# A change to a kernel

A Trainium2 kernel in Tile. Each change is traced through the code before it is run; then its result is given, and at the end why.

## The inputs

From the reference program:

~~~python
kernel_name = 'mk_macaron_d2_jaxref_r8_38b5b1'
~~~

The reference program's inputs, by name, type and shape:

~~~text
L0_attn_x: float32 [8, 256, 128]
L0_attn_w_q: float32 [128, 128]
L0_attn_w_k: float32 [128, 128]
L0_attn_w_v: float32 [128, 128]
L0_attn_w_o: float32 [128, 128]
L0_ffn_W_in: float32 [128, 128]
L0_ffn_in_norm_w: float32 [128]
L0_ffn_Wr: float32 [8, 128]
L0_ffn_expert_bias: float32 [8]
L0_ffn_Wg: float32 [8, 512, 128]
L0_ffn_Wu: float32 [8, 512, 128]
L0_ffn_Wd: float32 [8, 128, 512]
L0_ffn_enorm_w: float32 [8, 128]
L0_ffn_out_norm_w: float32 [128]
L0_ffn_W_out: float32 [128, 128]
L1_attn_W_uv: float32 [128, 256]
L1_attn_W_o: float32 [128, 128]
L1_attn_rpe_in_w: float32 [1, 32]
L1_attn_rpe_hid_w: float32 [3, 32, 32]
L1_attn_rpe_ln_g: float32 [3, 32]
L1_attn_rpe_ln_b: float32 [3, 32]
L1_attn_rpe_out_w: float32 [32, 128]
L1_attn_decay_gamma: float32 [128]
L1_ffn_W_r: float32 [128, 128]
L1_ffn_W_k: float32 [128, 128]
L1_ffn_W_v: float32 [128, 128]
L1_ffn_mu_r: float32 [128]
L1_ffn_mu_k: float32 [128]
~~~

## The kernel

This version passes the check below. Parts that the changes do not touch are left out, as marked.

~~~python
from contextlib import ExitStack
from functools import partial
import concourse.bass as bass
import concourse.tile as tile
from concourse import mybir
from concourse.bass import ts
from concourse.masks import make_identity
from concourse._compat import with_exitstack
F32 = mybir.dt.float32
AF = mybir.ActivationFunctionType
ALU = mybir.AluOpType
AX = mybir.AxisListType
PSUM = bass.MemoryType.PSUM
P = 128
B, S, D = 8, 256, 128
NCH = 4
TPC = 4
CT = TPC * P
H, HD = 16, 8
E, DFF = 8, 512
NFC = DFF // P
FEAT, LAYERS = 32, 3
RMS_EPS = 1.1920928955078125e-07
LN_EPS = 1e-05
GAMMA_LOW = 0.99
BIG = 1e30
I32 = mybir.dt.int32
NTOK = B * S
ROW = D + 1
TT = 256
NPAIR, NSING = 15, 9
NT = NPAIR + NSING
TURNS = [0, 1, 2, 15, 3, 4, 5, 16, 6, 7, 8, 17, 9, 10, 18, 11, 12, 19, 13, 14, 20]
MORE = [21, 22, 23]
REGION = NTOK + TT
HS_ROWS = E * REGION + 1
FAR = 1 << 20
EARLY = (0, 2), (2, 2), (4, 4), (8, 4), (12, 4)
LATE = (0, 4), (4, 4), (8, 4), (12, 2), (14, 2)
WALL = 3 * DFF + D
NEXT = (
    "01021030210201301201023003120021021"
    "21110203301231200230013112030301131"
    "12203211210230320131222233313133203"
    "01312022102303323210131130322323233"
)
TABLE = 2 * E + E * E + NSING * E + 2 * NT * E + NT + 3 * E
@with_exitstack
def macaron_kernel(ctx: ExitStack, tc: tile.TileContext, a: dict, out: bass.AP):
    nc = tc.nc
    const = ctx.enter_context(tc.tile_pool(name="const", bufs=1))
    resid = ctx.enter_context(tc.tile_pool(name="resid", bufs=1))
    norm = ctx.enter_context(tc.tile_pool(name="norm", bufs=2))
    small = ctx.enter_context(tc.tile_pool(name="small", bufs=4))
    xntp = ctx.enter_context(tc.tile_pool(name="xntp", bufs=4))
    banks = ctx.enter_context(ExitStack())
    psum = banks.enter_context(tc.tile_pool(name="psum", bufs=1, space=PSUM))
    turn = {"bank": 0, "pair": 0, "side": ("sa",)}
    def bank(name, tag=None):
        if tag is None or tag == "side":
            tags = ("sa", "sb", "px", "py", "pz") if tag is None else turn["side"]
            tag = tags[turn["bank"] % len(tags)]
            turn["bank"] += 1
        if tag[0] == "p":
            return bank_pair(name, tag)[:, 0, :]
        return psum.tile([P, 512], F32, tag=tag, name=name)
# ... lines 67 to 71 left out
    ident = const.tile([P, P], F32, tag="ident", name="ident")
    make_identity(nc, ident)
    ln_eps = const.tile([P, 1], F32, tag="ln_eps", name="ln_eps")
    nc.gpsimd.memset(ln_eps, LN_EPS)
    mhalf = const.tile([P, 1], F32, tag="mhalf", name="mhalf")
    nc.gpsimd.memset(mhalf, -0.5)
    rms_eps = const.tile([P, 1], F32, tag="rms_eps", name="rms_eps")
# ... lines 79 to 82 left out
    def load_x(c):
        nc.sync.dma_start(xs[c], x_src[:, ts(c, TPC), :])
    def pack(name, widths, rows=P):
        t = const.tile([rows, sum(widths)], F32, tag=name, name=name)
# ... lines 87 to 93 left out
    win, wr_t, inw, eb, tri, slot, base, order, tokid = pack(
        "pack1", [D, E, 1, E, P, 2, E, E, NCH * TPC * 2]
    )
    tokid = tokid.rearrange("p (t k) -> p t k", k=2).bitcast(I32)
    for c in range(1, NCH):
        load_x(c)
    ones = const.tile([P, P], F32, tag="ones", name="ones")
    nc.vector.memset(ones, 1.0)
    zero = const.tile([P, 2 * ROW], F32, tag="zero", name="zero")
    nc.vector.memset(zero, 0.0)
    warm = const.tile([P, 1], F32, tag="warm", name="warm")
# ... lines 105 to 107 left out
    hss = [tc.dram_tile([HS_ROWS, ROW], F32, name=f"hs{f}") for f in range(2)]
# ... lines 109 to 114 left out
    rpe_hid, rpe_out = pack("pack4", [LAYERS * FEAT, D], rows=FEAT)
# ... lines 116 to 121 left out
    om_r = const.tile([P, 1], F32, tag="om_r", name="om_r")
    om_k = const.tile([P, 1], F32, tag="om_k", name="om_k")
    def fold_mu():
        for dst, src in ((om_r, mu_r), (om_k, mu_k)):
            nc.vector.tensor_scalar(dst, src, -1.0, 1.0, ALU.mult, ALU.add)
    def power_of(out, base, exponent):
        tc.keep_in_program_order(nc.gpsimd.tensor_tensor(out, base, exponent, ALU.pow))
    def bc_last(ap, n):
        return ap.unsqueeze(len(ap.shape)).to_broadcast([*ap.shape, n])
    def inv_rms(src, dst, name, eps=rms_eps):
        n = src.shape[1]
        sq = norm.tile([P, n, D], F32, tag="sq", name=f"sq_{name}")
        nc.scalar.activation(sq, src, AF.Square)
        nc.vector.tensor_reduce(dst, sq, AX.X, ALU.add)
        nc.scalar.activation(dst, dst, AF.Sqrt, bias=eps, scale=1.0 / D)
        nc.vector.reciprocal(dst, dst)
# ... lines 138 to 142 left out
    tf = const.tile([P, 4, D], F32, tag="tf", name="tf")
    filt = const.tile([P, 2, D], F32, tag="filt", name="filt")
    rpe = ctx.enter_context(tc.tile_pool(name="rpe", bufs=2))
    def filter_pieces():
        st = {}
        def first():
# ... lines 149 to 151 left out
        def normed(l):
            h = st["h"]
            bs = rpe.tile([P, 2, 6], F32, tag="st", name=f"rpe_st{l}")
# ... lines 155 to 160 left out
            nc.vector.tensor_scalar(rs, mv[:, :, 1], LN_EPS, None, ALU.add)
            power_of(rs, rs, mhalf.to_broadcast([P, 2]))
            st["mv"], st["rs"] = mv, rs
        def scaled(l):
            h, mv, rs = st["h"], st["mv"], st["rs"]
            hn = rpe.tile([P, 2, FEAT], F32, tag="hn", name=f"rpe_hn{l}")
            for i in range(2):
                nc.vector.tensor_scalar(
                    hn[:, i, :], h[:, i, :], mv[:, i, 0:1], rs[:, i : i + 1], ALU.subtract, ALU.mult
                )
            row = [P, 2, FEAT]
            nc.vector.tensor_mul(hn, hn, rpe_g[:, l : l + 1, :].to_broadcast(row))
            nc.vector.tensor_add(hn, hn, rpe_b[:, l : l + 1, :].to_broadcast(row))
            st["hn"] = hn
        def turned(name):
            src = st["hn"]
            pt = bank(f"prpe_{name}", "sa")[0:FEAT, 0:S]
            for i in range(2):
                nc.tensor.transpose(pt[:, ts(i, P)], src[:, i, :], ident)
            st["ht"] = rpe.tile([FEAT, S], F32, tag="ht", name=f"rpe_ht_{name}")
            nc.vector.tensor_copy(st["ht"], pt)
        def hidden(l):
            ph = bank(f"prh{l}", "sa")[:, 0 : 2 * FEAT].rearrange("p (i f) -> p i f", i=2)
            for i in range(2):
                nc.tensor.matmul(ph[:, i, :], st["ht"][:, ts(i, P)], rpe_hid[:, l, :], start=True, stop=True)
# ... lines 186 to 188 left out
        def last():
            pp = bank("prt", "sa")[:, 0 : 2 * D].rearrange("p (i d) -> p i d", i=2)
            for i in range(2):
                nc.tensor.matmul(pp[:, i, :], st["ht"][:, ts(i, P)], rpe_out, start=True, stop=True)
            nc.vector.tensor_copy(filt, pp)
        pieces = [first]
# ... lines 195 to 202 left out
    def decay_pieces():
        st = {}
        def base_():
# ... lines 206 to 208 left out
            nc.vector.tensor_scalar(st["lg"], st["lg"], half, GAMMA_LOW + half, ALU.mult, ALU.add)
# ... lines 210 to 215 left out
        def transform():
            pf = bank("ptf", "sb").rearrange("p (q d) -> p q d", q=4)
            for q in range(4):
                for i in range(2):
                    nc.tensor.matmul(
                        pf[:, q, :], dft[:, i, ts(q, P)], filt[:, i, :], start=(i == 0), stop=(i == 1)
                    )
            nc.vector.tensor_copy(tf, pf)
        return [base_, power, transform]
    win_r = const.tile([P, D + E], F32, tag="win_r", name="win_r")
    wmean = const.tile([P, 1], F32, tag="wmean", name="wmean")
    nc.vector.tensor_reduce(wmean, win, AX.X, ALU.add)
    nc.vector.tensor_scalar(wmean, wmean, 1.0 / D, None, ALU.mult)
    nc.vector.tensor_scalar(win, win, wmean, None, ALU.subtract)
    wrn = const.tile([P, E], F32, tag="wrn", name="wrn")
    nc.vector.tensor_scalar(wrn, wr_t, inw, None, ALU.mult)
    pwr = bank("pwr", "sa")[:, 0 : D + E]
    nc.tensor.transpose(pwr[:, 0:D], win, ident)
    nc.tensor.matmul(pwr[:, D : D + E], win, wrn, start=True, stop=True)
    nc.scalar.copy(win_r, pwr)
    wout_o = const.tile([P, D], F32, tag="wout_o", name="wout_o")
    def fold_out():
        nc.vector.tensor_scalar(wout_o, wout_t, onw, 0.5, ALU.mult, ALU.mult)
    def cuts(*shapes):
        o = 0
        for *dims, n in shapes:
            k = n * dims[0] if dims else n
            ap = tabc[:, o : o + k]
            yield ap.rearrange("p (a b) -> p a b", b=n) if dims else ap
            o += k
    thr, upto, nth, tof, eof, tid, vals = cuts((2, E), (E, E), (NSING, E), (NT, E), (NT, E), (NT,), (3, E))
    hrows = [const.tile([P, TPC, 2, ROW], F32, tag=f"hrow{c}", name=f"hrow{c}") for c in range(NCH)]
    lsel = const.tile([P, NCH * TPC, 2], F32, tag="lsel", name="lsel")
    macc = const.tile([P, len(EARLY) + 1, E], F32, tag="macc", name="macc")
    nc.vector.memset(macc[:, 0, :], 0.0)
    def dispatch(f, i, parts, mp):
        t0, nt = parts[i]
        n = f"f{f}_{i}"
        st = {}
        paced = f == 1 and i < len(parts) - 2
        x = xs[t0 // TPC][:, t0 % TPC : t0 % TPC + nt, :]
        hrow = hrows[t0 // TPC][:, t0 % TPC : t0 % TPC + nt]
        slots = slice(t0, t0 + nt)
        def turned():
            pt = bank(f"pxt_{n}", "sa")
            for t in range(nt):
                nc.tensor.transpose(pt[:, ts(t, P)], x[:, t, :], ident)
            st["xt"] = xntp.tile([P, CT], F32, tag="xnt", name=f"xnt_{n}")
            nc.scalar.copy(st["xt"][:, 0 : nt * P], pt[:, 0 : nt * P])
            st["u"] = mp.tile([P, TPC, D + E], F32, tag="u", name=f"u_{n}")[:, 0:nt]
            st["ss"] = small.tile([P, nt], F32, tag="ss", name=f"ss_{n}")
        def measured():
            bs = small.tile([P, nt, 6], F32, tag="ast", name=f"ast_{n}")
            mv = small.tile([P, nt, 2], F32, tag="amv", name=f"amv_{n}")
            for t in range(nt):
                nc.vector.bn_stats(bs[:, t, :], x[:, t, :])
            for t in range(nt):
                nc.vector.bn_aggr(mv[:, t, :], bs[:, t, :])
            st["z"] = small.tile([P, nt], F32, tag="z", name=f"z_{n}")
            nc.vector.tensor_scalar(st["z"], mv[:, :, 1], RMS_EPS, RMS_EPS * LN_EPS, ALU.mult, ALU.add)
        def product(i):
            if 2 * i >= nt:
                return
            pp = bank(f"pin_{n}_{i}", "sa" if f else None)[:, 0 : 2 * (D + E)]
            pp = pp.rearrange("p (j d) -> p j d", j=2)
            for j in range(2):
                nc.tensor.matmul(
                    pp[:, j, :], st["xt"][:, ts(2 * i + j, P)], win_r, start=True, stop=True
                )
            u = st["u"][:, 2 * i : 2 * i + 2]
            nc.scalar.copy(u, pp)
            sq = norm.tile([P, 2, D], F32, tag="sq", name=f"sqin_{n}_{i}")
            for j in range(2):
                t = 2 * i + j
                nc.scalar.activation(
                    sq[:, j], u[:, j, 0:D], AF.Square, accum_out=st["ss"][:, t : t + 1]
                )
        def normed():
            ri = small.tile([P, nt], F32, tag="ri", name=f"ri_{n}")
            nc.vector.scalar_tensor_tensor(ri, st["ss"], 1.0 / D, st["z"], ALU.mult, ALU.add)
            if f == 0:
                nc.vector.tensor_copy(hrow[:, :, :, D].bitcast(I32), tokid[:, slots])
            if f == 0 or i >= len(parts) - 2:
                nc.scalar.activation(ri, ri, AF.Sqrt)
                nc.vector.reciprocal(ri, ri)
            else:
                power_of(ri, ri, mhalf.to_broadcast([P, nt]))
            st["ri"] = ri
        def logits():
            st["lg"] = small.tile([P, nt, E], F32, tag="lg", name=f"lg_{n}")
            nc.vector.tensor_mul(st["lg"], st["u"][:, :, D : D + E], bc_last(st["ri"], E))
        def scaled(ts_=range(nt)):
# ... lines 308 to 310 left out
        def choice(k):
# ... lines 312 to 320 left out
            nc.vector.tensor_tensor(eq, lb, bc_last(mx, E), ALU.is_equal)
            nc.vector.tensor_mul(eq, eq, order.unsqueeze(1).to_broadcast(sh))
            nc.vector.tensor_reduce(mx, eq, AX.X, ALU.max)
            nc.vector.tensor_tensor(one[:, :, k, :], eq, bc_last(mx, E), ALU.is_equal)
            if k == 0:
                nc.vector.scalar_tensor_tensor(lb, one[:, :, 0, :], -BIG, lb, ALU.mult, ALU.add)
# ... lines 327 to 329 left out
        def places():
            sh, sh2 = [P, nt, E], [P, nt, 2, E]
            one, mask = st["one"], st["mask"]
            pr = bank(f"prank_{n}", "sa" if f else "sb")[:, 0 : nt * E].rearrange("p (t e) -> p t e", t=nt)
# ... lines 334 to 342 left out
            nc.tensor.matmul(
                pr, ones, macc[:, i : i + 1, :].to_broadcast(sh), start=False, stop=True
            )
            cnt = small.tile([P, E], F32, tag="cnt", name=f"cnt_{n}")
            nc.vector.tensor_reduce(cnt, mask.rearrange("p t e -> p e t"), AX.X, ALU.add)
            nc.vector.tensor_add(macc[:, i + 1, :], macc[:, i, :], cnt)
            both = small.tile(sh2, F32, tag="both", name=f"both_{n}")
            nc.vector.tensor_mul(both, st["lg"].unsqueeze(2).to_broadcast(sh2), one)
            nc.vector.tensor_reduce(lsel[:, slots, :], both, AX.X, ALU.add)
            at = small.tile(sh, F32, tag="at_row", name=f"at_row_{n}")
            nc.vector.tensor_add(at, pr, base.unsqueeze(1).to_broadcast(sh))
            nc.vector.tensor_mul(both, at.unsqueeze(2).to_broadcast(sh2), one)
            pos = small.tile([P, nt, 2], F32, tag="pos", name=f"pos_{n}")
            nc.vector.tensor_reduce(pos, both, AX.X, ALU.add)
            st["posi"] = small.tile([P, nt, 2], I32, tag="posi", name=f"posi_{n}")
# ... lines 358 to 361 left out
        def rows(ts_=range(nt)):
            for t in ts_:
                if paced:
                    nc.vector.tensor_copy(st["posi"][:, t, :], st["pos"][:, t, :])
                for k in range(2):
                    ins = nc.gpsimd.indirect_dma_start(
                        out=hss[f],
                        out_offset=bass.IndirectOffsetOnAxis(ap=st["posi"][:, t, k : k + 1], axis=0),
                        in_=hrow[:, t, k, :],
                        in_offset=None,
                    )
                    tc.declare_no_dep(ins.ins, group=f"hs{f}", reason="rows of their own")
                    tc.add_to_no_dep_group(f"hs{f}", ins.ins)
                    tc.keep_in_program_order(ins)
        halves, choices = ([partial(p, i) for i in range(2)] for p in (product, choice))
        if f == 0:
            return turned, *halves, measured, both(normed, logits, scaled), *choices, places, rows
        return turned, *halves, measured, normed, logits, scaled, *choices, places, rows
    def table(f, parts, mp):
        def t_(shape, name, dt=F32):
            return mp.tile(shape, dt, tag=f"tab_{name}", name=f"tab_{name}_{f}", bufs=1)
        pc = bank(f"pcnt_{f}", "sb")[:, 0:E]
        nc.tensor.matmul(pc, ones, macc[:, len(parts), :], start=True, stop=True)
        cnt = t_([P, E], "cnt")
        nc.vector.tensor_copy(cnt, pc)
        if f == 0:
            first = t_([P, E], "first", I32)
            nc.vector.tensor_tensor(first, pc, base, ALU.add)
            zeros(first)
        sh2 = [P, 2, E, E]
        over = t_(sh2, "over")
        for k in range(2):
            nc.vector.tensor_tensor(
                over[:, k], bc_last(cnt, E), thr[:, k : k + 1, :].to_broadcast([P, E, E]), ALU.is_gt
            )
        num = t_([P, 2, E], "num")
        nc.vector.tensor_reduce(num, over, AX.X, ALU.add)
        nc.vector.tensor_sub(num[:, 1], num[:, 1], num[:, 0])
        for k in range(2):
            nc.vector.tensor_mul(over[:, k], num[:, k : k + 1, :].to_broadcast([P, E, E]), upto)
        cum = t_([P, 2, E], "cum")
        nc.vector.tensor_reduce(cum, over, AX.X, ALU.add)
        sh = [P, NT, E]
        room = t_([P, max(NT, 3 * NSING) * E], "room")
        le = room[:, 0 : NT * E].rearrange("p (t e) -> p t e", e=E)
        nc.vector.tensor_tensor(le, cum[:, 0:1, :].to_broadcast(sh), tof, ALU.is_le)
        has = t_([P, 3, NT], "has")
        et, j, valid = (has[:, k, :] for k in range(3))
        nc.vector.tensor_reduce(et, le, AX.X, ALU.add)
        nc.vector.tensor_mul(le, le, num[:, 0:1, :].to_broadcast(sh))
        nc.vector.tensor_reduce(j, le, AX.X, ALU.add)
        nc.vector.scalar_tensor_tensor(j, j, -float(TT), tid, ALU.mult, ALU.add)
        nc.vector.tensor_scalar(valid, et, float(E), None, ALU.is_lt)
        nc.vector.tensor_mul(has[:, 0:2, :], has[:, 0:2, :], has[:, 2:3, :].to_broadcast([P, 2, NT]))
        spare = t_([P, 1], "spare")
        nc.vector.tensor_scalar(spare, cum[:, 0, E - 1 : E], -float(NPAIR), 0.0, ALU.add, ALU.max)
        nc.vector.scalar_tensor_tensor(
            cum[:, 1, :], spare.to_broadcast([P, E]), 2.0, cum[:, 1, :], ALU.mult, ALU.add
        )
        odd = t_([P, NSING, E], "odd")
# ... lines 422 to 424 left out
        nc.vector.tensor_scalar(vals[:, 1, :], num[:, 0, :], float(TT), None, ALU.mult)
        own = room[:, 0 : 3 * NSING * E].rearrange("p (i k e) -> p i k e", k=3, e=E)
        for k in range(3):
            nc.vector.tensor_mul(own[:, :, k, :], odd, vals[:, k : k + 1, :].to_broadcast(sho))
        single = t_([P, NSING, 3], "single")
        nc.vector.tensor_reduce(single, own, AX.X, ALU.add)
        nc.vector.tensor_add(
            has[:, :, NPAIR:], has[:, :, NPAIR:], single.rearrange("p i k -> p k i")
        )
        tab = t_([P, 2, NT + 1], "tab", I32)
        nc.vector.tensor_copy(tab[:, 1, 0:NT], et)
        row = t_([P, NT], "row")
        nc.vector.scalar_tensor_tensor(row, et, float(REGION), j, ALU.mult, ALU.add)
        nc.vector.tensor_scalar(tab[:, 0, 0:NT], row, 1.0, None, ALU.add)
        nc.vector.tensor_tensor(le, bc_last(et, E), eof, ALU.is_equal)
        nc.vector.tensor_mul(le, le, cnt.unsqueeze(1).to_broadcast(sh))
        left = t_([P, NT], "left")
        nc.vector.tensor_reduce(left, le, AX.X, ALU.add)
        nc.vector.tensor_mul(left, left, valid)
        nc.vector.tensor_sub(left, left, j)
        free = t_([P, NT, 2], "free")
        nc.vector.tensor_tensor(free, bc_last(left, 2), slot.unsqueeze(1).to_broadcast([P, NT, 2]), ALU.is_le)
        far = t_([P, 2, NT, 2], "far", I32)
        nc.vector.tensor_scalar(far[:, 0], free, -float(FAR - 1), float(FAR - 1), ALU.mult, ALU.add)
        nc.vector.tensor_scalar(far[:, 1], free, float(FAR), None, ALU.mult)
        nc.vector.tensor_copy(tab[:, 0, NT:], cum[:, 1, E - 1 : E])
        return tab, far
    def zeros(first):
        for e in range(E):
            queue = (nc.sync, nc.scalar)[e % 2]
            row = nc.values_load(
                first[0:1, e : e + 1], engines=[queue.engine], min_val=1, max_val=HS_ROWS - TT
            )
            ins = queue.dma_start(
                hss[0][bass.ds(row, TT), :].rearrange("(p r) w -> p (r w)", p=P), zero
            )
            tc.declare_no_dep(ins.ins, group="hs0", reason="rows of their own")
            tc.add_to_no_dep_group("hs0", ins.ins)
    def clear_rows(e, zeros_):
        row = 1 + e * REGION
        dst = hss[1][row : row + NTOK, :].rearrange("(p r) w -> p (r w)", p=P)
        nc.sync.dma_start(dst, zeros_)
    def weigh_up(f, mp):
        g = mp.tile([P, NCH * TPC, 2], F32, tag="gates", name=f"gates_{f}", bufs=1)
        mx = mp.tile([P, NCH * TPC], F32, tag="gmx", name=f"gmx_{f}", bufs=1)
        nc.vector.tensor_reduce(mx, lsel, AX.X, ALU.max)
        nc.vector.tensor_sub(g, lsel, bc_last(mx, 2))
        nc.scalar.activation(g, g, AF.Exp)
        nc.vector.tensor_reduce(mx, g, AX.X, ALU.add)
        nc.vector.reciprocal(mx, mx)
        nc.vector.tensor_mul(g, g, bc_last(mx, 2))
        return g
    def experts(f, tab, far, y2, mp, pieces):
        SP = mybir.EngineType.SP
        hst, w, ht, hg = {}, {}, {}, {}
        def blocks(t):
            return 2 if t < NPAIR else 1
        def fetch_weights(t):
            n = f"f{f}_{t}"
            e = nc.values_load(tab[0:1, 1, t : t + 1], engines=[SP], min_val=0, max_val=E - 1)
            w[t] = mp.tile([P, WALL], F32, tag="w", name=f"w_{n}", bufs=4)
            wall = a["wall"][bass.ds(e, 1), :, :].rearrange("o p f -> p (o f)")
            ends = (0, DFF, 2 * DFF, WALL) if f and t == TURNS[0] else (0, WALL)
            for o, end in zip(ends, ends[1:]):
                nc.sync.dma_start(w[t][:, o:end], wall[:, o:end])
        def fetch_rows(t):
            n, m = f"f{f}_{t}", blocks(t)
            row = nc.values_load(tab[0:1, 0, t : t + 1], engines=[SP], min_val=1, max_val=HS_ROWS - TT)
            hst[t] = mp.tile([P, 2, ROW], F32, tag="hst", name=f"hst_{n}", bufs=4)[:, 0:m]
            nc.sync.dma_start(hst[t], hss[f][bass.ds(row, m * P), :].rearrange("(s p) c -> p s c", p=P))
        def turn_rows(t):
            n, m = f"f{f}_{t}", blocks(t)
            pt = bank(f"pht_{n}", "sa")[:, 0 : m * P]
            for s in range(m):
                nc.tensor.transpose(pt[:, ts(s, P)], hst[t][:, s, 0:D], ident)
            ht[t] = mp.tile([P, TT], F32, tag="ht", name=f"ht_{n}", bufs=2)[:, 0 : m * P]
            nc.vector.tensor_scalar(ht[t], pt, inw, None, ALU.mult)
        def hidden(t, name, o):
            m = blocks(t)
            ph = bank_pair(f"{name}_f{f}_{t}")
            ph = (ph if m == 2 else ph[:, 0:1]).rearrange("p i (k t) -> p (i k) t", t=m * P)
            for k in range(NFC):
                nc.tensor.matmul(
                    ph[:, k, :], w[t][:, o + k * P : o + k * P + P], ht[t], start=True, stop=True
                )
            return ph
        def gate(t):
            pg = hidden(t, "pg", 0)
            sg = mp.tile([P, NFC, TT], F32, tag="sg", name=f"sg_f{f}_{t}", bufs=1)
            sg = sg[:, :, 0 : blocks(t) * P]
            nc.scalar.activation(sg, pg, AF.Silu)
            return sg
        def up(t, sg):
            pu = hidden(t, "pu", DFF)
            hg[t] = mp.tile([P, NFC, TT], F32, tag="hg", name=f"hg_f{f}_{t}", bufs=2)
            hg[t] = hg[t][:, :, 0 : blocks(t) * P]
            nc.vector.tensor_mul(hg[t], pu, sg)
        def down(t):
            n, m = f"f{f}_{t}", blocks(t)
            py = bank(f"py_{n}", "sb")[:, 0 : m * D].rearrange("p (s d) -> p s d", s=m)
            for s in range(m):
                for k in range(NFC):
                    nc.tensor.matmul(
                        py[:, s, :],
                        hg[t][:, k, ts(s, P)],
                        w[t][:, 2 * DFF + k * D : 2 * DFF + k * D + D],
                        start=(k == 0),
                        stop=(k == NFC - 1),
                    )
            yrow = mp.tile([P, 2, ROW], F32, tag="yrow", name=f"yrow_{n}", bufs=2)[:, 0:m]
            sq = mp.tile([P, 2, D], F32, tag="ysq", name=f"ysq_{n}", bufs=2)
            for s in range(m):
                nc.scalar.activation(sq[:, s], py[:, s], AF.Square, accum_out=yrow[:, s, D : D + 1])
            nc.vector.tensor_mul(
                yrow[:, :, 0:D], py, w[t][:, 3 * DFF : WALL].unsqueeze(1).to_broadcast([P, m, D])
            )
            idx = mp.tile([P, 2], I32, tag="idx", name=f"idx_{n}", bufs=3)[:, 0:m]
            nc.vector.tensor_tensor(
                idx, hst[t][:, :, D].bitcast(I32), far[:, 0, t, 0:m], ALU.bitwise_and
            )
            nc.vector.tensor_tensor(idx, idx, far[:, 1, t, 0:m], ALU.bitwise_or)
            for s in range(m):
                ins = nc.gpsimd.indirect_dma_start(
                    out=y2,
                    out_offset=bass.IndirectOffsetOnAxis(ap=idx[:, s : s + 1], axis=0),
                    in_=yrow[:, s, :],
                    in_offset=None,
                    bounds_check=2 * NTOK - 1,
                    oob_is_err=False,
                )
                tc.declare_no_dep(ins.ins, group=f"y2{f}", reason="rows of their own")
                tc.add_to_no_dep_group(f"y2{f}", ins.ins)
        def work(turns, pieces):
            n = len(turns)
            for t in turns[:3]:
                for fetch in (fetch_rows, fetch_weights) if f else (fetch_weights, fetch_rows):
                    fetch(t)
            turn_rows(turns[0])
            for i, t in enumerate(turns):
                sg = gate(t)
                if i + 1 < n:
                    turn_rows(turns[i + 1])
                up(t, sg)
                if i < len(pieces):
                    pieces[i]()
                if i > 0:
                    down(turns[i - 1])
                if i + 3 < n:
                    fetch_rows(turns[i + 3])
                    fetch_weights(turns[i + 3])
            down(turns[-1])
        work(TURNS, pieces)
        used = nc.values_load(tab[0:1, 0, NT : NT + 1], min_val=0, max_val=NSING)
        with tc.If(used > len(TURNS) - NPAIR):
            work(MORE, [])
    def combine(f, c, gates, y2, mp, work=None, half=None, tiles=(0, TPC), st=None):
        t0, nt = tiles
        n = f"f{f}_{c}_{t0}"
        here, own = slice(t0, t0 + nt), range(nt)
        st = {} if st is None else st
        def work_(tag, name):
            tag = {"A": "acc", "B": "at", "C": "sq"}[tag]
            return norm.tile([P, TPC, D], F32, tag=tag, name=f"{name}_{n}")
        work = work or work_
        half = half or (lambda tag, name: bank(f"{name}_{n}", "side"))
        my = {}
        def fetch():
            if "y" not in st:
                st["y"] = mp.tile([P, 2, TPC, ROW], F32, tag="y", name=f"y_{n}", bufs=4 if f else 2)
            for k in range(2):
                r = k * NTOK + c * CT + t0 * P
                src = y2[r : r + nt * P, :].rearrange("(t p) c -> p t c", p=P)
                nc.sync.dma_start(st["y"][:, k, here], src)
        def sums():
            my["cf"] = small.tile([P, 2, nt], F32, tag="cf", name=f"cf_{n}")
            y = st["y"][:, :, here, D]
            nc.vector.tensor_scalar(my["cf"], y, 1.0 / D, RMS_EPS, ALU.mult, ALU.add)
            power_of(my["cf"], my["cf"], mhalf.unsqueeze(2).to_broadcast([P, 2, nt]))
        def added():
            y, cf = st["y"][:, :, here], my["cf"]
            at = slice(c * TPC + t0, c * TPC + t0 + nt)
            nc.vector.tensor_mul(cf, cf, gates[:, at, :].rearrange("p t k -> p k t"))
            acc = work("A", "acc")
            for t in own:
                nc.scalar.activation(acc[:, t], y[:, 0, t, 0:D], AF.Copy, scale=cf[:, 0, t : t + 1])
            for t in own:
                nc.vector.scalar_tensor_tensor(
                    acc[:, t], y[:, 1, t, 0:D], cf[:, 1, t : t + 1], acc[:, t], ALU.mult, ALU.add
                )
            my["acc"] = acc
        def turned():
            acc = my["acc"]
            pt = half("a", "pan")
            for t in own:
                nc.tensor.transpose(pt[:, ts(t, P)], acc[:, t, :], ident)
            my["at"] = work("B", "at").rearrange("p t d -> p (t d)")
            nc.scalar.copy(my["at"][:, 0 : nt * P], pt[:, 0 : nt * P])
            my["ss"] = small.tile([P, nt], F32, tag="ss", name=f"oss_{n}")
            sq = work("C", "osq")
            for t in own:
                nc.scalar.activation(sq[:, t], acc[:, t], AF.Square, accum_out=my["ss"][:, t : t + 1])
        def produced():
            ri = small.tile([P, nt], F32, tag="ri", name=f"ori_{n}")
            nc.vector.tensor_scalar(ri, my["ss"], 1.0 / D, RMS_EPS, ALU.mult, ALU.add)
            power_of(ri, ri, mhalf.to_broadcast([P, nt]))
            pp = half("b", "pout").rearrange("p (t d) -> p t d", t=TPC)
            for t in own:
                nc.tensor.matmul(pp[:, t, :], my["at"][:, ts(t, P)], wout_o, start=True, stop=True)
            my["ri"], my["pp"] = ri, pp
        def update():
            x = xs[c][:, here]
            for t in own:
                nc.vector.scalar_tensor_tensor(
                    x[:, t], my["pp"][:, t], my["ri"][:, t : t + 1], x[:, t], ALU.mult, ALU.add
                )
        return fetch, sums, added, turned, produced, update
    def stagger(chunks, lag):
        n = len(chunks[0])
        for s in range(lag * (len(chunks) - 1) + n):
            for c, stages in enumerate(chunks):
                if 0 <= s - lag * c < n:
                    stages[s - lag * c]()
    def run_experts(f, parts, y2, gp, pieces):
        with tc.tile_pool(name=f"moe{f}", bufs=2, reuse_waits="tile") as mp:
            tab, far = table(f, parts, gp)
            gates = weigh_up(f, gp) if f else None
            experts(f, tab, far, y2, mp, pieces)
        return gates or weigh_up(f, gp)
    def heads(hp):
# ... lines 654 to 657 left out
        def constant_pieces():
            def lanes(t):
                tc.keep_in_program_order(nc.gpsimd.memset(t, 0.0))
                for gp in range(2):
                    col = (HD + 1) * gp + HD
                    ones_col = t[:, :, ts(gp, H // 2), col : col + 1]
                    tc.keep_in_program_order(nc.gpsimd.memset(ones_col, 1.0))
            def clear(t):
                tc.keep_in_program_order(nc.gpsimd.memset(t, 0.0))
            def ones_row(t):
                row = onehot.unsqueeze(2).to_broadcast([P, 4, CT])
                tc.keep_in_program_order(nc.gpsimd.tensor_copy(t, row))
# ... lines 670 to 674 left out
        def attention(mixing, leaving, filter_ends):
            scale = HD**-0.5
            with tc.tile_pool(name="at2", bufs=2, reuse_waits="tile") as a2:
                lns, normed, flat, qkc, osbs, ccs, cts, ess, tops = ({} for _ in range(9))
                def norm_sums(c, tiles=(0, TPC)):
                    t0, nt = tiles
                    st = small.tile([P, nt, 6], F32, tag="ast", name=f"ast_{c}_{t0}")
                    mv = small.tile([P, nt, 2], F32, tag="amv", name=f"amv_{c}_{t0}")
                    for t in range(nt):
                        nc.vector.bn_stats(st[:, t, :], xs[c][:, t0 + t, :])
                    for t in range(nt):
                        nc.vector.bn_aggr(mv[:, t, :], st[:, t, :])
                    rs = small.tile([P, nt], F32, tag="ars", name=f"ars_{c}_{t0}")
                    nc.vector.tensor_scalar(rs, mv[:, :, 1], LN_EPS, None, ALU.add)
                    power_of(rs, rs, mhalf.to_broadcast([P, nt]))
                    lns[c, t0] = mv, rs
                def norm_rows(c, tiles=(0, TPC)):
                    t0, nt = tiles
                    mv, rs = lns[c, t0]
                    off = small.tile([P, nt], F32, tag="off", name=f"off_{c}_{t0}")
                    nc.vector.scalar_tensor_tensor(off, mv[:, :, 0], -1.0, rs, ALU.mult, ALU.mult)
                    xn = norm.tile([P, TPC, D], F32, tag="xn", name=f"xn_a_{c}_{t0}")
                    for t in range(nt):
                        sc, b = rs[:, t : t + 1], off[:, t : t + 1]
                        x = xs[c][:, t0 + t, :]
                        if c == 1 and t % 2:
                            nc.vector.tensor_scalar(xn[:, t, :], x, sc, b, ALU.mult, ALU.add)
                        else:
                            nc.scalar.activation(xn[:, t, :], x, AF.Identity, bias=b, scale=sc)
                    normed[c, t0] = xn
                def turn_rows(c, tiles=(0, TPC)):
                    t0, nt = tiles
                    pt = bank(f"pxn_a_{c}_{t0}", "side")
                    for t in range(nt):
                        nc.tensor.transpose(pt[:, ts(t, P)], normed[c, t0][:, t, :], ident)
                    xt = xntp.tile([P, CT], F32, tag="xnt", name=f"xnt_a_{c}_{t0}")
                    nc.scalar.copy(xt[:, 0 : nt * P], pt[:, 0 : nt * P])
                    flat[c, t0] = xt
                def to_heads(c, tiles=(0, TPC), part=None):
                    t0, nt = tiles
                    m = nt * P
                    if part != 1:
                        qkc[c, t0] = a2.tile([P, 2, CT], F32, tag="qkc", name=f"qkc_{c}_{t0}")[:, :, 0:m]
                    which = slice(0, 2) if part is None else slice(part, part + 1)
                    pp = bank(f"pqk_{c}_{t0}_{part}", "side").rearrange("p (i s) -> p i s", s=m)
                    for i, w in enumerate((wq_t, wk_t)[which]):
                        nc.tensor.matmul(pp[:, i], w, flat[c, t0][:, 0:m], start=True, stop=True)
                    nc.scalar.copy(qkc[c, t0][:, which], pp)
                    if part == 0:
                        return
                    there = tc.dram_tile([P, 2, m], F32, name=f"heads{c}_{t0}")
                    nc.sync.dma_start(there, qkc[c, t0])
                    back = there.rearrange("(j g d) i s -> j d i g s", j=4, g=4)
                    for j in range(4):
                        nc.sync.dma_start(
                            qks[c % 2][32 * j : 32 * j + HD, :, :, t0 * P : t0 * P + m], back[j]
                        )
                def heads_of_first(g):
                    m = P - HD * g
                    pp = bank(f"pqk1_{g}", "side").rearrange("p (i s) -> p i s", i=2)
                    for i in range(2):
                        w = (wq_t, wk_t)[i][:, HD * g : P]
                        nc.tensor.matmul(pp[0:m, i, :], w, flat[0, 0][:, 0:S], start=True, stop=True)
                    nc.vector.tensor_scalar(
                        ks[0][0:m, g, 0:S], pp[0:m, 1, :], lanes8[0:m], onehot[0:m], ALU.mult, ALU.add
                    )
                    nc.scalar.activation(qs[0][0:m, g, 0:S], pp[0:m, 0, :], AF.Copy, scale=lanes8[0:m])
                def values(c, tiles=(0, TPC)):
                    t0, nt = tiles
                    pv = bank(f"pv_{c}_{t0}", "side").rearrange("p (t d) -> p t d", t=TPC)[:, 0:nt]
                    for t in range(nt):
                        nc.tensor.matmul(pv[:, t, :], flat[c, t0][:, ts(t, P)], wv_t, start=True, stop=True)
                    pv = pv.rearrange("p t (h d) -> p t h d", h=H)
                    for gp in range(2):
                        col, h = (HD + 1) * gp, ts(gp, H // 2)
                        nc.scalar.copy(vs[c % 2][:, t0 : t0 + nt, h, col : col + HD], pv[:, :, h, :])
                def turn_back(b):
                    pt = bank(f"pot_{b}", "sa")
                    for i in range(2):
                        for g2 in range(2):
                            nc.tensor.transpose(pt[:, ts(2 * i + g2, P)], osbs[b][:, g2, ts(i, P)], ident)
                    pt = pt.rearrange("p (n e) -> p n e", e=32)
                    pt = pt[:, :, 0 : 2 * (HD + 1)].rearrange("p n (k d) -> p n k d", k=2)
                    ccs[b] = a2.tile([P, H, 2, HD], F32, tag="cc", name=f"cc_{b}")
                    rc = small.tile([P, H, 2], F32, tag="rc", name=f"rc_{b}")
                    nc.vector.reciprocal(rc, pt[:, :, :, HD])
                    nc.vector.tensor_mul(ccs[b], pt[:, :, :, 0:HD], bc_last(rc, HD))
                def turn_heads(b):
                    pc = bank(f"pcc_{b}", "sa")[:, 0:S]
                    for i in range(2):
                        rows = ccs[b][:, ts(i, H // 2)].rearrange("p n k d -> p (n k d)")
                        nc.tensor.transpose(pc[:, ts(i, P)], rows, ident)
                    cts[b] = a2.tile([P, S], F32, tag="ct", name=f"ct_{b}")
                    nc.scalar.copy(cts[b], pc)
                def out_heads(b):
                    pp = bank(f"pwo_{b}", "sa")[:, 0:S].rearrange("p (i d) -> p i d", i=2)
                    for i in range(2):
                        nc.tensor.matmul(pp[:, i, :], cts[b][:, ts(i, P)], wo_t, start=True, stop=True)
                    x = xs[b // 2][:, (b % 2) * 2 : (b % 2) * 2 + 2, :]
                    nc.vector.tensor_add(x, pp, x)
# ... lines 775 to 815 left out
                def turn_top(s):
                    b, g, c, col = place(s)
                    pt = bank_pair(f"pmt_{s}", "py")[:, 0, 0:S]
                    for i in range(2):
                        nc.tensor.transpose(
                            pt[:, ts(i, P)],
                            ms[b % 2][:, i, ts(g, 4), :].rearrange("p h d -> p (h d)"),
                            ident,
                        )
                    qa = a2.tile([P, S], F32, tag="qa", name=f"qa_{s}")
                    nc.vector.tensor_add(qa, pt, qs[c][:, g, col : col + S])
                    tops[s] = qa
                def power(s, jp, sc):
                    es = a2.tile([P, 2, 2, S], F32, tag="es", name=f"es_{s}_{jp}", bufs=4)
                    nc.scalar.activation(es, sc, AF.Exp, scale=scale)
                    ess[s, jp] = es
                def average(s):
                    b, g, c, _ = place(s)
                    if g == 0:
                        average.po = bank(f"po_{b}", "sb").rearrange("p (g s) -> p g s", g=2)
                    po = average.po[:, g // 2, :]
                    for i in range(2):
                        for j in range(4):
                            nc.tensor.matmul(
                                po[32 * j : 32 * j + 32, :],
                                vs[c][:, (b % 2) * 2 + i, (g % 2) * (H // 2) + (g // 2) * 4 + j, :],
                                ess[s, j // 2][:, j % 2, i, :],
                                start=(g % 2 == 0 and i == 0),
                                stop=(g % 2 == 1 and i == 1),
                            )
                    if g == 3:
                        osbs[b] = a2.tile([P, 2, S], F32, tag="osb", name=f"osb_{b}")
                        nc.scalar.copy(osbs[b], average.po)
                last = 4 * B
                places_ = {(s, h): [] for s in range(last + 8) for h in "ab"}
                def at(s, h, *pieces):
                    places_[s, h] += pieces
                blank = a2.tile([P, NTOK // P * ROW], F32, tag="blank", name="blank", bufs=1)
                at(4, "b", lambda: tc.keep_in_program_order(nc.gpsimd.memset(blank, 0.0)))
                for e, s in enumerate((6, 7, 8, 9, 15, 16, 17, 18)):
                    at(s, "b", partial(clear_rows, e, blank))
                seqs = (0, 2), (2, 2)
                seq1 = [partial(f, 0, seqs[1]) for f in (norm_sums, norm_rows, turn_rows, to_heads, values)]
                at(0, "a", partial(heads_of_first, 1))
                at(0, "b", seq1[2], partial(heads_of_first, 2))
                at(1, "a", seq1[3], partial(values, 0, seqs[0]))
                at(1, "b", partial(heads_of_first, 3))
                for n in range(1, NCH):
                    sums, added, turned, produced, update = mixing[n + 1]
                    o = 8 * n - 8
                    if n == 1:
                        at(0, "b", sums)
                        at(1, "b", added)
                        o += 1
                    else:
                        at(o - 1, "b", sums)
                        at(o, "b", added)
# ... lines 873 to 899 left out
                turned, half0, half1, measured, normed_, logits, scaled, *choices, places, rows = leaving[0]
# ... lines 901 to 910 left out
                for i in range(TPC):
                    at(25 + i, "b", partial(rows, [i]))
                turned, half0, half1, measured, normed_, logits, scaled, *choices, places, rows = leaving[1]
# ... lines 914 to 922 left out
                for i in range(TPC):
                    at(29 + i, "b", partial(rows, [i]))
                turned, half0, half1, measured, normed_, logits, scaled, *choices, places, rows = leaving[2]
# ... lines 926 to 934 left out
                at(32, "b", places, partial(rows, [0]))
                at(33, "a", partial(rows, [1]))
                at(33, "b", partial(rows, [2]))
                rest = partial(rows, [3])
                turned, half0, half1, measured, normed_, logits, scaled, *choices, places, rows = leaving[3]
# ... lines 940 to 943 left out
                at(
# ... lines 945 to 959 left out
                    rows,
# ... lines 961 to 970 left out
                first, second = ([*mixing[i]] for i in range(2))
                first += [partial(f, 0, seqs[0]) for f in (norm_sums, norm_rows, turn_rows)]
                first.append(partial(heads_of_first, 0))
                second += seq1[:2]
                lag = 2
                for i, step in enumerate(first):
# ... lines 977 to 1012 left out
    def tail(gates, y2):
        with (
            tc.tile_pool(name="work", bufs=1, reuse_waits="tile") as wp,
            tc.tile_pool(name="banks", bufs=1, space=PSUM, reuse_waits="tile") as bp,
        ):
# ... lines 1018 to 1023 left out
            def normed(c, n):
                st = {}
                def sums():
# ... lines 1027 to 1034 left out
                    nc.vector.tensor_scalar(rs, mv[:, :, 1], LN_EPS, None, ALU.add)
                    power_of(rs, rs, mhalf.to_broadcast([P, TPC]))
                    st["mv"], st["rs"] = mv, rs
                def rows():
                    off = small.tile([P, TPC], F32, tag="off", name=f"off_{n}_{c}")
                    nc.vector.scalar_tensor_tensor(
                        off, st["mv"][:, :, 0], -1.0, st["rs"], ALU.mult, ALU.mult
# ... lines 1042 to 1051 left out
                def turned():
                    st["pt"] = half(c, "a", f"pt_{n}")
                    for t in range(TPC):
                        nc.tensor.transpose(st["pt"][:, ts(t, P)], st["xn"][:, t, :], ident)
                return st, [sums, rows, turned]
            def project(out, xt, w):
                for t in range(TPC):
                    nc.tensor.matmul(out[:, t, :], xt[:, ts(t, P)], w, start=True, stop=True)
            def channel_mix(c, n):
                st, steps = normed(c, n)
                def mixed():
# ... lines 1063 to 1066 left out
                    for name, om in (("k", om_k), ("r", om_r)):
                        xm = st[name]
                        nc.vector.scalar_tensor_tensor(
                            xm[:, :, 1:S], pt[:, :, 0 : S - 1], om, xm[:, :, 1:S], ALU.mult, ALU.add
                        )
                def keys():
# ... lines 1073 to 1078 left out
                    nc.scalar.activation(st["ka"], st["ka"], AF.Square)
# ... lines 1080 to 1087 left out
                def update():
                    th, x = st["th"], xs[c]
                    nc.vector.scalar_tensor_tensor(th, th, 1.0, st["pv"], ALU.add, ALU.mult)
                    nc.vector.scalar_tensor_tensor(x, th, 0.25, x, ALU.mult, ALU.add)
                return [*steps, mixed, keys, receptance, values, update]
            def gated_conv(c):
                st, steps = normed(c, "g")
                seqs = (P, 2, 2, D)
                def copied():
                    st["xt"] = work(c, "B", "gxt", (P, CT))
                    nc.scalar.copy(st["xt"], st["pt"])
# ... lines 1099 to 1112 left out
                def transformed(part):
                    pf = half(c, "ba"[part], f"pvf{part}").rearrange("p (k f) -> p k f", k=2)
                    for k in range(2):
                        for i in range(2):
                            nc.tensor.matmul(
                                pf[:, k, :],
                                dft[:, i, ts(2 * part + k, P)],
# ... lines 1120 to 1135 left out
                def back():
                    po = half(c, "b", "pgo")
                    for b in range(2):
                        for q in range(4):
                            nc.tensor.matmul(
                                po[:, ts(b, S)],
# ... lines 1142 to 1168 left out
            def store(c):
                nc.sync.dma_start(out_dst[:, ts(c, TPC), :], xs[c])
# ... lines 1171 to 1188 left out
        for after, ahead in ((1, 3), (2, 4)):
# ... lines 1190 to 1192 left out
    y2s = [tc.dram_tile([2 * NTOK, ROW], F32, name=f"y2{f}") for f in range(2)]
    with tc.manual_schedule(engines={EN.PE, EN.DVE, EN.Activation, EN.SP}):
        with tc.tile_pool(name="rows0", bufs=2) as gp:
            stagger([dispatch(0, i, EARLY, gp) for i in range(len(EARLY))], 4)
# ... lines 1197 to 1199 left out
            with tc.tile_pool(name="heads", bufs=1, reuse_waits="tile") as hp:
# ... lines 1201 to 1203 left out
                gates = run_experts(0, EARLY, y2s[0], gp, [both(*two) for two in zip(early, idle)])
                mixed = combined(0, gates, y2s[0], gp)
                attention(mixed, [dispatch(1, i, LATE, gp) for i in range(len(LATE))], decays[1:])
            gates = run_experts(1, LATE, y2s[1], gp, [])
            banks.close()
            tail(gates, y2s[1])
def _constants():
# ... lines 1211 to 1217 left out
    tokid = np.concatenate([tok, tok + NTOK], axis=2).astype(np.int32).reshape(P, -1)
# ... lines 1219 to 1221 left out
    table = np.concatenate(
        [
            TT * e + P,
            TT * e,
# ... lines 1226 to 1229 left out
            TT * pair + P * np.concatenate([np.zeros(NPAIR), half]),
# ... lines 1231 to 1235 left out
    onehot = np.zeros((P, 1))
    onehot[HD::32] = 1.0
    return {
        "tri": p < p.T,
        "slot": np.concatenate([p, p + P], axis=1),
        "base": np.tile(REGION * e + 1, (P, 1)),
# ... lines 1242 to 1250 left out
def kernel(**inputs):
# ... lines 1252 to 1259 left out
    def rows(v):
# ... lines 1261 to 1265 left out
    laid = {
        "x": i["L0_attn_x"],
        "pack1": side_by_side(
# ... lines 1269 to 1271 left out
            rows(i["L0_ffn_expert_bias"]),
            c["tri"],
            c["slot"],
            c["base"],
# ... lines 1276 to 1279 left out
        "pack3": side_by_side(
# ... lines 1281 to 1283 left out
            rows(i["L1_attn_rpe_in_w"]),
            rows(i["L1_attn_rpe_ln_g"]),
            rows(i["L1_attn_rpe_ln_b"]),
# ... lines 1287 to 1292 left out
        "pack5": side_by_side(
# ... lines 1294 to 1297 left out
            rows(i["L1_attn_decay_gamma"]),
# ... lines 1299 to 1330 left out
~~~

## The check

Each version is built for the chip and then run in the instruction-level simulator with its race detector on. The run must end, and the outputs must be finite and agree with the reference within bounds. A version can fail by a data race, a semaphore race, a deadlock, NaN or inf, wrong values, a read of memory that it has not written, or a refusal by the build. The simulator fills memory that was never written with NaN and refuses most reads of bytes that still belong to an earlier tile. Tile gives a tile its slot at its first write; tiles of one tag take their slots in the order in which the code first writes them, while other ready work may be reordered; a deadlock over slots is found when the kernel is built. The race detector takes semaphore waits and drains, with what follows from them, as order. Queue order serves between TensorE's matmuls and transposes, except in the row-tile case below; on another engine it does not order a compute instruction's write after an earlier compute instruction's read, whatever the distance. It also counts as data races, when nothing orders them, two engines on one PSUM bank and 32-partition quadrant, reads included; two matmuls from different row tiles of one tiling mode into one bank and quadrant; and two Pool instructions in which different Q7 cores both read or both write the same 16 partitions, the cores being counted from each operand's start partition. A wait on an engine's compute instruction covers its earlier compute instructions. Most reads of SBUF or PSUM bytes last written under another tensor's name are refused, padding included.

## Change 1, to the kernel above

~~~diff
--- before.py
+++ after.py
@@ -384,10 +384,6 @@
         nc.tensor.matmul(pc, ones, macc[:, len(parts), :], start=True, stop=True)
         cnt = t_([P, E], "cnt")
         nc.vector.tensor_copy(cnt, pc)
-        if f == 0:
-            first = t_([P, E], "first", I32)
-            nc.vector.tensor_tensor(first, pc, base, ALU.add)
-            zeros(first)
         sh2 = [P, 2, E, E]
         over = t_(sh2, "over")
         for k in range(2):
@@ -445,25 +441,10 @@
         free = t_([P, NT, 2], "free")
         nc.vector.tensor_tensor(free, bc_last(left, 2), slot.unsqueeze(1).to_broadcast([P, NT, 2]), ALU.is_le)
         far = t_([P, 2, NT, 2], "far", I32)
-        nc.vector.tensor_scalar(far[:, 0], free, -float(FAR - 1), float(FAR - 1), ALU.mult, ALU.add)
+        nc.vector.tensor_scalar(far[:, 0], free, 1.0, None, ALU.subtract)
         nc.vector.tensor_scalar(far[:, 1], free, float(FAR), None, ALU.mult)
         nc.vector.tensor_copy(tab[:, 0, NT:], cum[:, 1, E - 1 : E])
         return tab, far
-    def zeros(first):
-        for e in range(E):
-            queue = (nc.sync, nc.scalar)[e % 2]
-            row = nc.values_load(
-                first[0:1, e : e + 1], engines=[queue.engine], min_val=1, max_val=HS_ROWS - TT
-            )
-            ins = queue.dma_start(
-                hss[0][bass.ds(row, TT), :].rearrange("(p r) w -> p (r w)", p=P), zero
-            )
-            tc.declare_no_dep(ins.ins, group="hs0", reason="rows of their own")
-            tc.add_to_no_dep_group("hs0", ins.ins)
-    def clear_rows(e, zeros_):
-        row = 1 + e * REGION
-        dst = hss[1][row : row + NTOK, :].rearrange("(p r) w -> p (r w)", p=P)
-        nc.sync.dma_start(dst, zeros_)
     def weigh_up(f, mp):
         g = mp.tile([P, NCH * TPC, 2], F32, tag="gates", name=f"gates_{f}", bufs=1)
         mx = mp.tile([P, NCH * TPC], F32, tag="gmx", name=f"gmx_{f}", bufs=1)
@@ -492,6 +473,10 @@
             row = nc.values_load(tab[0:1, 0, t : t + 1], engines=[SP], min_val=1, max_val=HS_ROWS - TT)
             hst[t] = mp.tile([P, 2, ROW], F32, tag="hst", name=f"hst_{n}", bufs=4)[:, 0:m]
             nc.sync.dma_start(hst[t], hss[f][bass.ds(row, m * P), :].rearrange("(s p) c -> p s c", p=P))
+        def strike(t):
+            bits = hst[t].bitcast(I32)
+            keep = far[:, 0, t, 0 : blocks(t)]
+            nc.vector.tensor_tensor(bits, bits, bc_last(keep, ROW), ALU.bitwise_and)
         def turn_rows(t):
             n, m = f"f{f}_{t}", blocks(t)
             pt = bank(f"pht_{n}", "sa")[:, 0 : m * P]
@@ -540,9 +525,8 @@
             )
             idx = mp.tile([P, 2], I32, tag="idx", name=f"idx_{n}", bufs=3)[:, 0:m]
             nc.vector.tensor_tensor(
-                idx, hst[t][:, :, D].bitcast(I32), far[:, 0, t, 0:m], ALU.bitwise_and
+                idx, hst[t][:, :, D].bitcast(I32), far[:, 1, t, 0:m], ALU.bitwise_or
             )
-            nc.vector.tensor_tensor(idx, idx, far[:, 1, t, 0:m], ALU.bitwise_or)
             for s in range(m):
                 ins = nc.gpsimd.indirect_dma_start(
                     out=y2,
@@ -559,6 +543,8 @@
             for t in turns[:3]:
                 for fetch in (fetch_rows, fetch_weights) if f else (fetch_weights, fetch_rows):
                     fetch(t)
+            for t in turns[:2]:
+                strike(t)
             turn_rows(turns[0])
             for i, t in enumerate(turns):
                 sg = gate(t)
@@ -569,6 +555,8 @@
                     pieces[i]()
                 if i > 0:
                     down(turns[i - 1])
+                if i + 2 < n:
+                    strike(turns[i + 2])
                 if i + 3 < n:
                     fetch_rows(turns[i + 3])
                     fetch_weights(turns[i + 3])
@@ -850,10 +838,6 @@
                 places_ = {(s, h): [] for s in range(last + 8) for h in "ab"}
                 def at(s, h, *pieces):
                     places_[s, h] += pieces
-                blank = a2.tile([P, NTOK // P * ROW], F32, tag="blank", name="blank", bufs=1)
-                at(4, "b", lambda: tc.keep_in_program_order(nc.gpsimd.memset(blank, 0.0)))
-                for e, s in enumerate((6, 7, 8, 9, 15, 16, 17, 18)):
-                    at(s, "b", partial(clear_rows, e, blank))
                 seqs = (0, 2), (2, 2)
                 seq1 = [partial(f, 0, seqs[1]) for f in (norm_sums, norm_rows, turn_rows, to_heads, values)]
                 at(0, "a", partial(heads_of_first, 1))
~~~

### Trace

1. The diff, in its order.
 - `table`, first hunk: drops `first` (an I32 [P,8] tile), its add of `pc` and `base`, and the call `zeros(first)`.
 - `table`, second hunk: `far[:, 0]` becomes `free - 1.0`, written as I32. `far[:, 1]` is unchanged.
 - The definitions of `zeros` and `clear_rows` are removed.
 - `strike(t)` is added: an in-place I32 AND on `hst[t]`, tag "hst", bufs=4.
 - `down`: the index is now one OR instead of AND then OR.
 - `work`: strikes turns 0 and 1 up front, then turn i+2 in iteration i.
 - `attention`: drops `blank`, its Pool memset, and eight `clear_rows` calls onto `hss[1]`.

2. Mask values. `free` holds 1 where `left <= slot`, otherwise 0. The old pair gave AND mask 0 or 0xFFFFF, and OR mask FAR or 0. The new `far[:, 0]` is 0 for a free slot and -1, all bits set, for a used one. Both 0.0 and -1.0 convert exactly to I32. The form `tensor_scalar(dst, src, 1.0, None, ALU.subtract)` matches `nc.vector.tensor_scalar(win, win, wmean, None, ALU.subtract)` in argument positions. The mask is right.

3. Index in `down`. A used slot carries token id & -1, the id itself, OR 0. A free slot carries 0 OR FAR = 1048576, above `bounds_check=2 * NTOK - 1` = 4095, and is dropped under `oob_is_err=False`. Ids are below 4096, so losing the 0xFFFFF mask changes nothing. This holds only if the strike precedes `down`, taken next.

4. Order of strikes by hand, n = 21. Before the loop, turns 0, 1, 2 are fetched and positions 0 and 1 struck; `turn_rows(turns[0])` follows.
 - i=0: `turn_rows` of position 1 (struck), strike of position 2, fetch of position 3.
 - i=1: `turn_rows` of position 2 (struck at i=0), strike of position 3 (fetched at i=0), fetch of 4.
 - i=10: `turn_rows` of 11, struck at i=9; strike of 12, fetched at i=9.
 - i=18: strike of 20, the last, fetched at i=17. i=19 turns position 20. i=20 strikes nothing.
 For MORE, n=3: 0 and 1 up front, position 2 at i=0, turned at i=1. Every transposed row is struck first.

5. Slots of "hst". At i, `fetch_rows` of position i+3 needs the slot of position i-1. `down(turns[i - 1])` comes earlier in program text and is that tile's last reader. Strike of i+2 touches a different slot, and no new wait points forward, so no slot cycle arises. Position 4 takes slot 0 at i=1, after `down` of position 0.

6. Operand legality of `strike`. `hst[t]` is [P,m,129] in SBUF; `bits` is the same shape as I32; `bc_last(keep, ROW)` is [P,m,129] with a zero last step. All operands start at partition 0, so no quadrant mismatch arises. The Trainium skill, on its scalar-operands and raw-bit page, says logical ops are exact on the 32-bit lane, so NaN bits AND 0 give 0. Output and first input coincide element by element, and two-input operations do not use the two-port split. PSUM is not involved. Each `far` entry is written in `table` before `experts` runs.

7. Neighbours on DVE: the strike writes all of `hst[t]`; the following reads by the PE transpose and the DVE index OR are tracked tile accesses, so Tile orders them by semaphore. The write follows the fetch DMA by the same tracking. No PSUM bank gains an access. The untouched `zero` constant is written and no longer read in the printed lines, which harms nothing.

8. Removed blocks and what they supplied. Question: who now writes the rows of `hss[f]` beyond each expert's count? The only remaining printed writer is the indirect scatter in `rows`, one row per (token, choice): `out=hss[f]`, 2 × 2048 = 4096 rows of the 18433. `hss` comes from `tc.dram_tile`, with lines 109 to 114 unseen.

9. What the fetch reads. `hss[f][bass.ds(row, m * P), :]` takes the whole 256 or 128 rows, whatever the count. Take a count of 500. `thr` for k=0 is 128, 384, 640, ..., so `num[:, 0]` = 2 pairs; for k=1 it is 0, 256, 512, ..., so 2 - 2 = 0 singles. Two pairs cover 512 rows, and rows 500 to 511 of the region have no writer. Previously `zeros` covered rows 500 to 755 for f=0, and `clear_rows` covered 0 to 2047 for f=1. A count that is a multiple of 128 would leave no gap, but eight counts summing to 4096 are not expected all to be so, in both layers.

10. Unused turns add to this. With `valid` = 0, `et` = 0 and `j` = 0, so the row is 1 and the tile reads expert 0's first 256 or 128 rows. Those are written only up to its count, usually all of them at an average of 512. The gap in step 9 does not need this case.

11. Does the strike close it? It acts on SBUF after the DMA has landed. It cleans NaN before the transposes, so the outputs would be finite and, for used rows, unchanged. But the DMA itself is a read of DRAM bytes that nothing wrote, and it moves the NaN fill into `hst`. The check names a read of memory that the version has not written as a failure, and the masking comes one instruction too late to avoid that read. Whether the simulator examines DMA sources, or only engine operands, is not shown by the printed lines; that is the doubt left.

12. Remaining places. For y2, each of the 4096 rows is still scattered once by used slots, so `combine` reads written data. Removing `blank` frees 16 × 129 × 4 = 8256 bytes per partition and a Pool memset; its only printed consumers, the `clear_rows` DMAs, go with it. The scatters of `rows` into `hss[1]` lose an earlier writer and so only lose waits.

13. Weighing. Masks, strike order, slots, operand rules and indices all hold, so wrong values, races and deadlock are unlikely. The one serious fault is the fetch of never-written `hss[f]` rows, met first in layer 0 at the first tile holding a partial count. If NaN is noticed only by engine arithmetic, the strike hides it and the version would pass. The forecast is a read of unwritten memory.

Verdict before the run: it reads memory that it has not written, or goes out of bounds (chance of passing: 36 in 100).

### Result

The version produced NaN or inf.

~~~text
NonfiniteError: hs0_102 has 1032 nan elements, 3.125%
~~~

## Why change 1 failed

Another version passed the same check. Against the failing version (the hunks that bear on the fault; 7 others are left out):

~~~diff
--- before.py
+++ after.py
@@ -384,6 +392,10 @@
         nc.tensor.matmul(pc, ones, macc[:, len(parts), :], start=True, stop=True)
         cnt = t_([P, E], "cnt")
         nc.vector.tensor_copy(cnt, pc)
+        if f == 0:
+            first = t_([P, E], "first", I32)
+            nc.vector.tensor_tensor(first, pc, base, ALU.add)
+            zeros(first)
         sh2 = [P, 2, E, E]
         over = t_(sh2, "over")
         for k in range(2):
@@ -441,10 +453,25 @@
         free = t_([P, NT, 2], "free")
         nc.vector.tensor_tensor(free, bc_last(left, 2), slot.unsqueeze(1).to_broadcast([P, NT, 2]), ALU.is_le)
         far = t_([P, 2, NT, 2], "far", I32)
-        nc.vector.tensor_scalar(far[:, 0], free, 1.0, None, ALU.subtract)
+        nc.vector.tensor_scalar(far[:, 0], free, -float(FAR - 1), float(FAR - 1), ALU.mult, ALU.add)
         nc.vector.tensor_scalar(far[:, 1], free, float(FAR), None, ALU.mult)
         nc.vector.tensor_copy(tab[:, 0, NT:], cum[:, 1, E - 1 : E])
         return tab, far
+    def zeros(first):
+        for e in range(E):
+            queue = (nc.sync, nc.scalar)[e % 2]
+            row = nc.values_load(
+                first[0:1, e : e + 1], engines=[queue.engine], min_val=1, max_val=HS_ROWS - TT
+            )
+            ins = queue.dma_start(
+                hss[0][bass.ds(row, TT), :].rearrange("(p r) w -> p (r w)", p=P), zero
+            )
+            tc.declare_no_dep(ins.ins, group="hs0", reason="rows of their own")
+            tc.add_to_no_dep_group("hs0", ins.ins)
+    def clear_rows(e, zeros_):
+        row = 1 + e * REGION
+        dst = hss[1][row : row + NTOK, :].rearrange("(p r) w -> p (r w)", p=P)
+        nc.sync.dma_start(dst, zeros_)
     def weigh_up(f, mp):
         g = mp.tile([P, NCH * TPC, 2], F32, tag="gates", name=f"gates_{f}", bufs=1)
         mx = mp.tile([P, NCH * TPC], F32, tag="gmx", name=f"gmx_{f}", bufs=1)
@@ -473,10 +500,6 @@
             row = nc.values_load(tab[0:1, 0, t : t + 1], engines=[SP], min_val=1, max_val=HS_ROWS - TT)
             hst[t] = mp.tile([P, 2, ROW], F32, tag="hst", name=f"hst_{n}", bufs=4)[:, 0:m]
             nc.sync.dma_start(hst[t], hss[f][bass.ds(row, m * P), :].rearrange("(s p) c -> p s c", p=P))
-        def strike(t):
-            bits = hst[t].bitcast(I32)
-            keep = far[:, 0, t, 0 : blocks(t)]
-            nc.vector.tensor_tensor(bits, bits, bc_last(keep, ROW), ALU.bitwise_and)
         def turn_rows(t):
             n, m = f"f{f}_{t}", blocks(t)
             pt = bank(f"pht_{n}", "sa")[:, 0 : m * P]
@@ -838,6 +858,10 @@
                 places_ = {(s, h): [] for s in range(last + 8) for h in "ab"}
                 def at(s, h, *pieces):
                     places_[s, h] += pieces
+                blank = a2.tile([P, NTOK // P * ROW], F32, tag="blank", name="blank", bufs=1)
+                at(4, "b", lambda: tc.keep_in_program_order(nc.gpsimd.memset(blank, 0.0)))
+                for e, s in enumerate((6, 7, 8, 9, 15, 16, 17, 18)):
+                    at(s, "b", partial(clear_rows, e, blank))
                 seqs = (0, 2), (2, 2)
                 seq1 = [partial(f, 0, seqs[1]) for f in (norm_sums, norm_rows, turn_rows, to_heads, values)]
                 at(0, "a", partial(heads_of_first, 1))
~~~

The change deletes `zeros(first)` and the `clear_rows` calls. The only printed writer left for `hss[f]` is the scatter in `rows`, one row per token and choice. `fetch_rows` still copies whole blocks: `hss[f][bass.ds(row, m * P), :]`.

The message fits that read. 1032 / 129 = 8 rows, and 1032 / 0.03125 = 33024 = 256 × 129, one pair fetch with m = 2. So a layer-0 fetch met 8 rows past an expert's count, still holding the NaN fill. Which expert or turn is not named.

`strike` comes too late: it ANDs `hst[t]` in SBUF, while the message names `hs0_102`, the DRAM source. The deciding rule, that NaN in the source of a copy fails the run, comes from the message.

The repair restores `first`, `zeros(first)` and the definitions of `zeros` and `clear_rows`, so the slack in layer 0 is written before it is fetched. It restores `blank` and its calls for layer 1, whose fault was not run. This is a cure: the bytes are written.

On a chip the stale bytes would be ANDed with 0 before the transposes, exactly according to the Trainium skill's raw-bit section, and free slots get the index `FAR`, which is dropped. By the code only the checker objects; not run.

The trace in hindsight. The forecast of failure and its place was right, though the check reports the unwritten rows as NaN, not as a read of unwritten memory. Steps 8 and 9 decided it: the scatter is the only writer left, and the block fetch runs past the count. Recounted: 8 × 2304 + 1 = 18433 rows; a count of 500 gives 2 pairs, 0 singles and 12 unwritten rows. The run's tile had 8.

Step 11 left open whether the simulator examines DMA sources; the result settles that it does, on a 256-row read of `hs0_102`. Step 10's "usually all of them" was a guess and was not needed. Step 8 noted the unseen lines 109 to 114; the message shows that they did not fill those rows.

The layer-1 gap of step 9 was not reached. The passing version has neither gap, since `zeros` and `clear_rows` are back.

To carry over. When a change replaces zero-filling a padded DRAM buffer with masking after the load, compare the rows that a block fetch copies with the rows still written. In this check NaN in the copy's source already fails, however well the SBUF copy is masked.
